# A change to a kernel

A Trainium2 kernel in raw Bass for eight cores. Each change is traced through the code before it is run; then its result is given, and at the end why.

## The inputs

From the reference program:

~~~python
kernel_name = 'mk_sandwich_d1_jaxref_1024_fff1e0'
def setup_inputs(seed: int = 0):
    np.random.seed(seed)
    _w = jnp.asarray
    def _L0_attn_setup():
        import jax, jax.numpy as jnp
        import numpy as np
        DIM_Q = 1024
        DIM_K = 1024
        DIM_V = 1024
        OUT_DIM = 1024
        B, N = (4, 2048)
        def _layer_norm(h, gamma, beta, eps=1e-05):
            mu = jnp.mean(h, axis=-1, keepdims=True)
            var = jnp.mean(jnp.square(h - mu), axis=-1, keepdims=True)
            return (h - mu) * jax.lax.rsqrt(var + eps) * gamma + beta
        key = jax.random.key(seed)
        ks = jax.random.split(key, 8)
        s_in = 1.0 / np.sqrt(DIM_Q)
        s_v = 1.0 / np.sqrt(DIM_V)
        return {'x': jax.random.normal(ks[0], (B, N, DIM_Q), dtype=jnp.float32), 'Wq': jax.random.normal(ks[1], (DIM_Q, DIM_K), dtype=jnp.float32) * s_in, 'Wk': jax.random.normal(ks[2], (DIM_Q, DIM_K), dtype=jnp.float32) * s_in, 'Wv': jax.random.normal(ks[3], (DIM_Q, DIM_V), dtype=jnp.float32) * s_in, 'Wfc': jax.random.normal(ks[4], (DIM_V, OUT_DIM), dtype=jnp.float32) * s_v, 'bfc': jax.random.normal(ks[5], (OUT_DIM,), dtype=jnp.float32) * 0.02, 'gamma': jnp.ones((DIM_V,), dtype=jnp.float32), 'beta': jnp.zeros((DIM_V,), dtype=jnp.float32)}
    _L0_attn_in = _L0_attn_setup()
    def _L0_ffn_setup():
        import jax, jax.numpy as jnp
        import numpy as np
        B, S, D = (8, 4096, 1024)
        E, R, K = (6, 16, 2)
        key = jax.random.key(seed)
        ks = jax.random.split(key, 9)
        sc = 0.02
        return {'x': jax.random.normal(ks[0], (B, S, D), jnp.float32), 'base_W': jax.random.normal(ks[1], (D, D), jnp.float32) * sc, 'base_b': jax.random.normal(ks[2], (D,), jnp.float32) * sc, 'shared_A': jax.random.normal(ks[3], (R, D), jnp.float32) * sc, 'shared_B': jax.random.normal(ks[4], (D, R), jnp.float32) * sc, 'routed_A': jax.random.normal(ks[5], (E, R, D), jnp.float32) * sc, 'routed_B': jax.random.normal(ks[6], (E, D, R), jnp.float32) * sc, 'router_W': jax.random.normal(ks[7], (E, D), jnp.float32) * sc, 'router_b': jax.random.normal(ks[8], (E,), jnp.float32) * sc}
    _L0_ffn_in = _L0_ffn_setup()
    _d = {
        "L0_attn_x": _L0_attn_in["x"],
        "L0_attn_Wq": _L0_attn_in["Wq"],
        "L0_attn_Wk": _L0_attn_in["Wk"],
        "L0_attn_Wv": _L0_attn_in["Wv"],
        "L0_attn_Wfc": _L0_attn_in["Wfc"],
        "L0_attn_bfc": _L0_attn_in["bfc"],
        "L0_attn_gamma": _L0_attn_in["gamma"],
        "L0_attn_beta": _L0_attn_in["beta"],
        "L0_ffn_base_W": _L0_ffn_in["base_W"],
        "L0_ffn_base_b": _L0_ffn_in["base_b"],
        "L0_ffn_shared_A": _L0_ffn_in["shared_A"],
        "L0_ffn_shared_B": _L0_ffn_in["shared_B"],
        "L0_ffn_routed_A": _L0_ffn_in["routed_A"],
        "L0_ffn_routed_B": _L0_ffn_in["routed_B"],
        "L0_ffn_router_W": _L0_ffn_in["router_W"],
        "L0_ffn_router_b": _L0_ffn_in["router_b"],
    }
    _x0 = _d["L0_attn_x"]
    _d["L0_attn_x"] = jax.random.normal(jax.random.fold_in(jax.random.key(seed), 1), (4, 8192, 1024), dtype=_x0.dtype)
    del _x0
    return _d
~~~

## The kernel

This version passes the check below. Parts that the changes do not touch are left out, as marked.

~~~python
import numpy as np
import concourse.bass as bass
import concourse.mybir as mybir
from concourse.bass_utils import run_bass_kernel_spmd
from contextlib import ExitStack
F32 = mybir.dt.float32
BF16 = mybir.dt.bfloat16
AF = mybir.ActivationFunctionType
ALU = mybir.AluOpType
AX = mybir.AxisListType
D = 1024
NCH = 8
SEQ = 8192
NBATCH = 4
NCORE = 8
GQ = 256
NG = 16
KT = 512
NKV = SEQ // KT
EPS = 1e-5
SCALE = 1.0 / 32.0
EXPB = -64.0
RING = 4
PTRING = 8
LAG = 2
XS = 3
XEARLY = 8
XB = 2
YR = 2
EPI_FROM = 4
NDIR = 4
NS = 118
NH = 113
EPI = [[], ["h0"], ["h1"], ["h2"], ["h3"], ["ss"], ["a0"], ["a1"], ["v0"], [],
       ["x0", "a2"], ["n0", "a3"], ["r0", "v1"], ["m0"], ["x1", "t0"],
       ["n1"], ["r1"], ["m1"], ["t1"], ["s"], ["gt"], [], ["w"], ["f0"],
       ["f1", "u0"], [], ["o0", "f2"], ["f3", "u1"], [], ["o1"]]
def kbs_of(g):
    kbs = list(range(g + 1))
    return kbs[::-1] if g % 2 == 1 else kbs
def diag(g, ms):
    return kbs_of(g)[ms // 4] == g
def half(g, ms):
    return diag(g, ms) and ms % 4 >= 2
def x_entries(tiles):
    n = len(tiles)
    out = []
    for k in range(n + 3):
        e = []
        for lag, st in ((3, "pt"), (2, "pb"), (1, "pr"), (0, "pa")):
            if 0 <= k - lag < n:
                e.append((st, 0, tiles[k - lag]))
        out.append(e)
    return out
def w_entries(lo, hi):
    out = []
    for k in range(lo, hi + 1):
        e = []
        if k > lo:
            e.append(("wd", 0, k - 1))
        if k < hi:
            e.append(("ws", 0, k))
        out.append(e)
    return out
def mixed(a, b):
    out, i = [], 0
    for n, e in enumerate(a):
        out.append(e)
        while i < len(b) and i * len(a) < (n + 1) * len(b):
            out.append(b[i])
            i += 1
    return out + b[i:]
WCH = ([("wv", c) for c in range(NCH)] + [("wf", c) for c in range(NCH)]
       + [("bw", c) for c in range(NCH)] + [("lb", 0)])
def prep_of(g):
    sb = lambda *k: x_entries([4 * i + j for i in k for j in range(4)])
    if g < EPI_FROM:
        cut = (0, 0, 5, 13, len(WCH))
        if cut[g] == cut[g + 1]:
            return sb(g + 1)
        if g + 1 >= NDIR:
            return sb(g + 1) + w_entries(cut[g], cut[g + 1])
        return mixed(sb(g + 1), w_entries(cut[g], cut[g + 1]))
    if g == EPI_FROM:
        return sb(5, 6)
    if g + 2 < NG:
        return sb(g + 2)
    return []
def staging():
    items = [(k, c) for c in range(NCH) for k in ("wq", "wk")]
    items += [("x", t) for t in range(4)]
    for g in range(NG):
        if g == EPI_FROM:
            early = len(items)
        for entry in prep_of(g):
            for st, _, n in entry:
                if st == "pa":
                    items.append(("x", n))
                elif st == "ws":
                    items.append(WCH[n])
    slots, before, prev = [], [], []
    for n in range(len(items)):
        slots.append(n % XEARLY if n < early else (n - early) % XS)
        old = [m for m in range(n) if slots[m] == slots[n]]
        before.append(len(old))
        prev.append(old[-1] if old else None)
    return items, early, slots, before, prev
ITEMS, NEARLY, XSLOT, XUSE, XPREV = staging()
NTH = {it: n for n, it in enumerate(ITEMS)}
def schedule():
    out = []
    for c in range(2 * NCH):
        out.append(("pc", 0, c))
    out.append(("A0", 0, 0))
    xe = x_entries(list(range(4)))
    for k in range(8):
        out.append(("A1", 0, k))
        if k < len(xe):
            out.extend(xe[k])
    out.append(("xh", 0, 0))
    for j in range(4):
        out.append(("q", 0, j))
    turns_all = (NG - 1) * len(EPI)
    steps_all = sum(4 * (g + 1) - LAG for g in range(EPI_FROM, NG))
    nturn = nstep = 0
    epi = []
    held = False
    back = list(range(1, NG - 1))
    def rows_back():
        if back and ("ys", back[0], 0) in out[:-24] and (
                "h3", back[0] - 1, 0) in out:
            out.append(("yl", back.pop(0), 0))
    def turn():
        nonlocal held
        for stage, g, _ in epi.pop(0):
            if stage == "a0" and g == 0:
                out.append(("cb", 0, 0))
            out.append((stage, g, 0))
            if stage == "f0":
                held = True
            if stage == "o1":
                held = False
    for g in range(NG):
        m_all = 4 * (g + 1)
        prep = prep_of(g)
        steps = list(range(0 if g == 0 else LAG, m_all))
        npr = len(prep)
        for n, ms in enumerate(steps):
            out.append(("S", g, ms))
            if ms >= 1 and diag(g, ms - 1):
                out.append(("mk", g, ms - 1))
            if ms >= LAG:
                out.append(("AV", g, ms - LAG))
            if g >= EPI_FROM:
                nstep += 1
            rows_back()
            while epi and nturn * steps_all < turns_all * nstep:
                turn()
                nturn += 1
            while (prep and not held
                   and (npr - len(prep)) * len(steps) < npr * (n + 1)):
                out.extend(prep.pop(0))
            if g and n == len(steps) // 2:
                if g + 1 < NG:
                    out.append(("xh", g + 1, 0))
        while held:
            turn()
            nturn += 1
        while prep:
            out.extend(prep.pop(0))
        if g == 0:
            out.append(("xh", 1, 0))
        if g == EPI_FROM - 1:
            out.append(("yl", 0, 0))
        if diag(g, m_all - 1):
            out.append(("mk", g, m_all - 1))
        if g + 1 < NG:
            out.append(("q", g + 1, 0))
        out.append(("AV", g, m_all - 2))
        if g + 1 < NG:
            out.append(("q", g + 1, 1))
        out.append(("AV", g, m_all - 1))
        out.append(("rb", g, 0))
        out.append(("fin", g, 0))
        if g + 1 < NG:
            out.append(("q", g + 1, 2))
            out.append(("q", g + 1, 3))
            for ms in range(LAG):
                out.append(("S", g + 1, ms))
                if ms and diag(g + 1, ms - 1):
                    out.append(("mk", g + 1, ms - 1))
            out.append(("ys", g, 0))
        epi += [[(s, g, 0) for s in turn_] for turn_ in EPI]
    while epi:
        turn()
    return out
ORDER = schedule()
MBASE = [sum(4 * (k + 1) for k in range(g)) for g in range(NG)]
BANKS = ("S0", "S1", "O0", "O1", "O2", "O3", "E0", "E1")
A1_BANKS = ("S0", "S1", "O0", "O1", "O2", "O3", "S0", "S1")
ONE_E = ("q", "h0", "h1", "h2", "h3", "ss", "a0", "a1", "a2", "a3", "t0",
         "t1", "s", "w", "f0", "f1", "f2", "f3", "pt", "rb")
def bank_uses():
    cnt = dict.fromkeys(BANKS, 0)
    use, ebank, turn = {}, {}, 0
    for tag in ORDER:
        stage, g, ms = tag
        if stage == "A0":
            banks = BANKS
        elif stage == "A1":
            banks = [A1_BANKS[ms]]
        elif stage == "S":
            banks = [f"S{(MBASE[g] + ms) % 2}"]
        elif stage == "AV" and ms == 0:
            banks = ["O0", "O1", "O2", "O3"]
        elif stage == "cb":
            banks = ["E0", "E1"]
        elif stage in ONE_E:
            banks = [f"E{turn % 2}"]
            ebank[tag] = turn % 2
            turn += 1
        else:
            banks = []
        for b in banks:
            use[tag + (b,)] = cnt[b]
            cnt[b] += 1
    return use, ebank
USE, EBANK = bank_uses()
def kv_loads():
    cache, used, count = {}, {}, [0] * RING
    loads, where = [], {}
    def slot(kb, future):
        for s, k in cache.items():
            if k == kb:
                return s
        if len(cache) < RING:
            s = len(cache)
        else:
            def nxt(k):
                return future.index(k) if k in future else 10 ** 9
            s = max(cache, key=lambda sl: nxt(cache[sl]))
        cache[s] = kb
        if count[s]:
            loads.append((kb, s, used[s]))
        else:
            assert kb == s < NDIR
        count[s] += 1
        return s
    for g in range(NG):
        kbs = kbs_of(g)
        slot_of = {kb: slot(kb, kbs) for kb in kbs[:RING - 1]}
        for ms in range(4 * (g + 1)):
            kbi, sbi = ms // 4, ms % 4
            if sbi == 0 and kbi + RING - 2 <= g:
                k2 = kbs[kbi + RING - 2]
                slot_of[k2] = slot(k2, kbs[max(0, kbi - 1):])
            s = slot_of[kbs[kbi]]
            where[g, ms] = (s, count[s])
            used[s] = MBASE[g] + ms + 1
    return loads, where
KV_LOADS, KV_AT = kv_loads()
def kv_places():
    av_at = {MBASE[g] + ms + 1: n for n, (st, g, ms) in enumerate(ORDER)
             if st == "AV"}
    pt_at = {ms: n for n, (st, g, ms) in enumerate(ORDER) if st == "pt"}
    at, last = {}, 0
    for kb, s, used in KV_LOADS:
        last = max(last, av_at[used], pt_at[4 * kb + 3])
        at.setdefault(last, []).append((kb, s, used))
    return at
KV_PLACES = kv_places()
MASKS = {}
for _tag in ORDER:
    if _tag[0] == "mk":
        MASKS[_tag[1], _tag[2]] = len(MASKS) + 1
def build():
    nc = bass.Bass("TRN2", target_bir_lowering=False,
                   detect_race_conditions=False,
                   dynamic_dma_scratch_size=8192)
    dr = {}
    def din(name, shape):
        dr[name] = nc.dram_tensor(name, shape, F32, kind="ExternalInput").ap()
    din("xkv", [64, 128, D])
    din("xq", [NG * 2, 128, D])
    for w in ("wqt", "wkt", "wv", "wfc", "basewt"):
        din(w, [NCH, 128, D])
    din("lb", [NH, D])
    din("bfc", [1, D])
    din("gT", [128, NCH])
    din("bT", [128, NCH])
    din("wsm", [D, NS])
    din("rb12", [128, 12])
    din("ident", [128, 128])
    din("masks", [128, 256])
    out = nc.dram_tensor("out", [NG, 2, 128, D], F32,
                         kind="ExternalOutput").ap()
    kscr = nc.dram_tensor("kscr", [NKV, 128, NCH * KT], BF16,
                          kind="Internal").ap()
    yscr = nc.dram_tensor("yscr", [NG, 128, NCH * GQ], BF16,
                          kind="Internal").ap()
    vscr = nc.dram_tensor("vscr", [NKV, 128, 4 * D], BF16,
                          kind="Internal").ap()
    st = ExitStack()
    with st:
        def sb(name, shape, dt):
            return st.enter_context(nc.sbuf_tensor("s_" + name, shape, dt))
        def sem(name):
            return st.enter_context(nc.semaphore(name))
        psS = [st.enter_context(nc.psum_tensor(f"psS{b}", [128, 512], F32))
               for b in range(2)]
        psO = st.enter_context(nc.psum_tensor("psO", [128, 2048], F32))
        psE = st.enter_context(nc.psum_tensor("psE", [128, 1024], F32))
        wa = sb("wa", [128, NCH * D], BF16)
        wv = sb("wv", [128, NCH * D], BF16)
        wfc = sb("wfc", [128, NCH * D], BF16)
        bw = sb("bw", [128, NCH * D], BF16)
        ktile = sb("ktile", [128, RING * NCH * KT], BF16)
        vtile = sb("vtile", [128, RING * 4 * D], BF16)
        xh = sb("xh", [128, YR * NCH * GQ], BF16)
        yb = sb("yb", [128, NCH * GQ], BF16)
        qp = sb("qp", [128, 2 * NCH * GQ], BF16)
        ptb = sb("ptb", [128, PTRING * GQ], BF16)
        acc = sb("acc", [128, 2 * GQ], F32)
        rinv = sb("rinv", [128, GQ], F32)
        tmp = sb("tmp", [128, 512], F32)
        xs = sb("xs", [128, XS * D], F32)
        xb = sb("xb", [128, XB * D], F32)
        av = sb("av", [128, D], F32)
        xn = sb("xn", [128, D], BF16)
        xnT = sb("xnT", [128, 2 * D], BF16)
        xk = sb("xk", [128, 2 * D], BF16)
        ks = sb("ks", [128, 2 * D], BF16)
        hT = sb("hT", [128, NCH * GQ], BF16)
        sq = sb("sq", [128, NCH * GQ], BF16)
        cbc = sb("cbc", [128, D], F32)
        wsm = sb("wsm", [128, NCH * NS], BF16)
        lb = sb("lb", [128, D], BF16)
        identb = sb("identb", [128, 128], BF16)
        masks = sb("masks", [128, 256], BF16)
        onesf = sb("onesf", [128, 128], F32)
        onesb = sb("onesb", [128, 1], BF16)
        gamT = sb("gamT", [128, NCH], F32)
        betT = sb("betT", [128, NCH], F32)
        rb12 = sb("rb12", [128, 12], F32)
        cst = sb("cst", [128, 2], F32)
        st_p = sb("st_p", [128, 2 * 14], F32)
        st_n = sb("st_n", [128, 2 * 14], F32)
        sc_a = sb("sc_a", [128, 32], F32)
        wst = sb("wst", [128, 8], F32)
        lgt = sb("lgt", [128, 2 * NS], F32)
        gsm = sb("gsm", [128, 64], F32)
        wh = sb("wh", [128, 2 * 128], BF16)
        whT = sb("whT", [128, 256], BF16)
        full = {b: sem(f"full_{b}") for b in BANKS}
        free = {b: sem(f"free_{b}") for b in BANKS}
        con = sem("consts")
        small_in = sem("small_in")
        bfc_in = sem("bfc_in")
        xs_in = [sem(f"xs_in{b}") for b in range(XEARLY)]
        xs_free = [sem(f"xs_free{b}") for b in range(XEARLY)]
        wq_rdy = sem("wq_rdy")
        wk_rdy = sem("wk_rdy")
        wsum_rdy = sem("wsum_rdy")
        wgt_rdy = sem("wgt_rdy")
        pst_rdy = sem("pst_rdy")
        prs_rdy = sem("prs_rdy")
        xk_rdy = sem("xk_rdy")
        ks_rdy = sem("ks_rdy")
        vst_out = [sem(f"vst_out{b}") for b in range(2)]
        kst_out = [sem(f"kst_out{b}") for b in range(2)]
        dir_out = [sem(f"dir_out{b}") for b in range(NDIR)]
        k_in = [sem(f"k_in{s}") for s in range(RING)]
        v_in = [sem(f"v_in{s}") for s in range(RING)]
        xh_in = [sem(f"xh_in{b}") for b in range(YR)]
        xb_in = [sem(f"xb_in{b}") for b in range(XB)]
        mask_done = sem("mask_done")
        av_done = sem("av_done")
        acc_done = sem("acc_done")
        y_out = [sem(f"y_out{b}") for b in range(YR)]
        y_in = sem("y_in")
        y_done = sem("y_done")
        h_rdy = sem("h_rdy")
        rh_rdy = sem("rh_rdy")
        ra_rdy = sem("ra_rdy")
        x1_done = sem("x1_done")
        nst_rdy = sem("nst_rdy")
        nrs_rdy = sem("nrs_rdy")
        xn_rdy = sem("xn_rdy")
# ... lines 389 to 394 left out
        def bank_of(b):
            n = int(b[1])
            if b[0] == "S":
                return psS[n][:]
            return (psO if b[0] == "O" else psE)[:, n * 512:(n + 1) * 512]
        def pt_ap(m, lo=0):
            off = (m % PTRING) * GQ
            return ptb[:, off + lo:off + GQ]
        SY, SH, SQ, SA, SX = range(XS, XEARLY)
        EARLY_USES = {b: XSLOT[:NEARLY].count(b) for b in range(XEARLY)}
        def xs_ap(n):
            b = XSLOT[n]
            if b >= XS:
                return {SY: yb[:].bitcast(F32), SH: hT[:].bitcast(F32),
                        SQ: sq[:].bitcast(F32), SA: av[:],
                        SX: xnT[:].bitcast(F32)}[b]
            return xs[:, b * D:(b + 1) * D]
        def staged(n):
            return 16 * (XUSE[n] + 1)
        def xb_ap(g, qb):
            s = (2 * g + qb) % XB
            return xb[:, s * D:(s + 1) * D]
        def xh_tile(t):
            if t // 4 < NDIR:
                return vtile[:, t * D:(t + 1) * D]
            return xk[:, (t % 2) * D:(t % 2 + 1) * D]
        def q_view(g, c, direct=False):
            if direct:
                return ktile[:, g * NCH * KT:(g + 1) * NCH * KT].rearrange(
                    "p (s t c q) -> p s t c q", s=2, t=2, c=NCH)[:, :, 0, c, :]
            o = (g % YR) * NCH * GQ
            return xh[:, o:o + NCH * GQ].rearrange(
                "p (s c q) -> p s c q", s=2, c=NCH)[:, :, c, :]
        def y_view(g, c):
            if g == NG - 1:
                return q_view(g, c)
            return yb[:].rearrange("p (s c q) -> p s c q", s=2,
                                   c=NCH)[:, :, c, :]
        def eb(tag):
            b = EBANK[tag]
            return psE[:, b * 512:(b + 1) * 512], f"E{b}"
        def after(tag, b):
            return USE[tag + (b,)] + 1
        with nc.Block() as block:
            @block.sync
            def _(e):
                seen = set()
                for n, (stage, g, ms) in enumerate(ORDER):
                    sbk = ms // 4
                    cols = slice((ms % 4) * D, (ms % 4 + 1) * D)
                    ring = slice((ms % 2) * D, (ms % 2 + 1) * D)
                    if stage == "pb" and sbk >= NDIR:
                        e.wait_ge(xk_rdy, ms + 1)
                        e.dma_start(out=vscr[sbk][:, cols],
                                    in_=xk[:, ring]).then_inc(
                                        vst_out[ms % 2], 16)
                    elif stage == "pt" and sbk >= NDIR:
                        e.wait_ge(ks_rdy, ms + 1)
                        e.dma_start(out=kscr[sbk][:, cols],
                                    in_=ks[:, ring]).then_inc(
                                        kst_out[ms % 2], 16)
                    elif stage == "pt" and ms % 4 == 3:
                        e.wait_ge(xk_rdy, ms + 1)
                        e.dma_start(
# ... lines 459 to 466 left out
                    elif stage == "xh":
# ... lines 468 to 470 left out
                        if g < NDIR:
                            e.wait_ge(ks_rdy, 4 * g + 3)
                            src = ktile[:, g * NCH * KT:(g + 1) * NCH * KT]
                        else:
                            for b in range(2):
                                e.wait_ge(kst_out[b],
# ... lines 477 to 490 left out
                    elif stage == "yl":
                        e.wait_ge(y_out[g % YR], 16 * (g // YR + 1))
                        if g == 0:
                            e.wait_ge(xs_free[SY], EARLY_USES[SY])
                        else:
                            b = eb(("h3", g - 1, 0))[1]
                            e.wait_ge(full[b], after(("h3", g - 1, 0), b))
                        e.dma_start(out=yb[:], in_=yscr[g]).then_inc(y_in, 16)
                    for kb, s, used in KV_PLACES.get(n, ()):
                        if kb not in seen:
                            seen.add(kb)
                            if kb < NDIR:
                                e.wait_ge(dir_out[kb], 32)
                            else:
                                nst = 16 * 2 * (kb + 1 - NDIR)
                                for b in range(2):
# ... lines 507 to 521 left out
            def _(e):
                srcs = {"wq": "wqt", "wk": "wkt", "wv": "wv", "wf": "wfc",
                        "bw": "basewt", "x": "xkv"}
                def load(n):
                    kind, c = ITEMS[n]
                    if XUSE[n]:
                        e.wait_ge(xs_free[XSLOT[n]], XUSE[n])
                    if kind == "lb":
                        e.dma_start(out=xs_ap(n)[0:NH, :],
                                    in_=dr["lb"]).then_inc(
                                        xs_in[XSLOT[n]], 16)
                    else:
                        e.dma_start(out=xs_ap(n),
                                    in_=dr[srcs[kind]][c]).then_inc(
                                        xs_in[XSLOT[n]], 16)
                def load_behind(m):
                    if m in XPREV:
                        load(XPREV.index(m))
# ... lines 540 to 577 left out
            def _(e):
                e.wait_ge(con, 1)
                for tag in ORDER:
# ... lines 581 to 593 left out
                    elif stage == "A0":
                        for k in range(0, 8, 2):
                            b = BANKS[k]
                            e.wait_ge(full[b], after(tag, b))
                            e.activation(
                                out=wa[:, k * 512:(k + 1) * 512],
                                in_=bank_of(b), func=AF.Copy).then_inc(
                                    free[b], 1)
                    elif stage == "A1" and ms % 2 == 0:
                        b = A1_BANKS[ms]
                        e.wait_ge(full[b], after(tag, b))
# ... lines 605 to 607 left out
                    elif stage == "ws":
                        kind, c = WCH[ms]
                        n = NTH[kind, c]
                        e.wait_ge(xs_in[XSLOT[n]], staged(n))
                        np_ = NH if kind == "lb" else 128
                        if ms >= 4:
                            e.wait_ge(wgt_rdy, ms - 3)
                        dst = {"wv": wv, "wf": wfc, "bw": bw, "lb": lb}[kind]
                        if kind in ("wf", "bw") and c == 0:
                            e.wait_ge(free["S1"],
                                      after(("A1", 0, 7), "S1"))
# ... lines 619 to 640 left out
                    elif stage == "pt":
                        bank, b = eb(tag)
                        e.wait_ge(full[b], after(tag, b))
                        if ms // 4 < NDIR:
                            dst = ktile[:, ms * D:(ms + 1) * D]
                        else:
                            if ms >= 4 * NDIR + 2:
                                e.wait_ge(kst_out[ms % 2],
# ... lines 649 to 656 left out
                    elif stage == "q":
                        bank, b = eb(tag)
                        e.wait_ge(full[b], after(tag, b))
                        if g >= 2 and ms == 0:
                            e.wait_ge(av_done, MBASE[g - 1])
                        o = (g % 2) * NCH * GQ + ms * 512
                        e.activation(out=qp[:, o:o + 512], in_=bank,
                                     func=AF.Copy).then_inc(free[b], 1)
                    elif stage == "S":
                        m = MBASE[g] + ms
                        b = f"S{m % 2}"
                        lo = 128 if half(g, ms) else 0
                        if m >= PTRING:
                            e.wait_ge(av_done, m - PTRING + 1)
# ... lines 671 to 676 left out
                    elif stage in ("h0", "h1", "h2", "h3"):
                        i = int(stage[1])
                        bank, b = eb(tag)
                        if g == 0 and i == 0:
                            e.wait_ge(xs_free[SH], EARLY_USES[SH])
                            e.wait_ge(xs_free[SQ], EARLY_USES[SQ])
# ... lines 683 to 704 left out
                    elif stage in ("v0", "v1"):
# ... lines 706 to 717 left out
                        e.activation(out=sc_a[:, 10 + qb:11 + qb],
                                     in_=sc_a[:, 9:10], func=AF.Exp,
                                     scale=-0.5).then_inc(ra_rdy, 1)
                    elif stage in ("r0", "r1"):
                        qb = int(stage[1])
                        e.wait_ge(nst_rdy, 2 * g + qb + 1)
# ... lines 724 to 728 left out
                        e.activation(out=sc_a[:, 14 + qb:15 + qb],
                                     in_=sc_a[:, 12:13], func=AF.Exp,
                                     scale=-0.5).then_inc(nrs_rdy, 1)
                    elif stage in ("t0", "t1"):
                        qb = int(stage[1])
                        bank, b = eb(tag)
                        if g == 0 and qb == 0:
                            e.wait_ge(xs_free[SX], EARLY_USES[SX])
                        elif qb == 0:
# ... lines 738 to 741 left out
                        e.activation(out=xnT[:, qb * D:(qb + 1) * D],
                                     in_=bank.bitcast(BF16),
                                     func=AF.Copy).then_inc(free[b], 1)
                    elif stage == "gt":
                        e.wait_ge(lg_rdy, g + 1)
                        for qb in range(2):
# ... lines 748 to 753 left out
                    elif stage == "w":
                        bank, b = eb(tag)
                        e.wait_ge(full[b], after(tag, b))
                        e.activation(out=whT[0:NH, :],
                                     in_=bank.bitcast(BF16)[0:NH, 0:256],
                                     func=AF.Copy).then_inc(free[b], 1)
                    elif stage in ("f0", "f1", "f2", "f3"):
                        i = int(stage[1])
                        bank, b = eb(tag)
# ... lines 763 to 784 left out
            def _(e):
# ... lines 786 to 793 left out
                for tag in ORDER:
# ... lines 795 to 804 left out
                    elif stage == "A0":
                        for k in range(1, 8, 2):
                            b = BANKS[k]
                            e.wait_ge(full[b], after(tag, b))
                            e.tensor_copy(
                                out=wa[:, k * 512:(k + 1) * 512],
                                in_=bank_of(b)).then_inc(free[b], 1)
                    elif stage == "A1" and ms % 2 == 1:
                        b = A1_BANKS[ms]
                        e.wait_ge(full[b], after(tag, b))
# ... lines 815 to 817 left out
                    elif stage == "wd":
                        kind, c = WCH[ms]
                        n = NTH[kind, c]
                        np_ = NH if kind == "lb" else 128
                        mean = wst[0:np_, ms % 4:ms % 4 + 1]
                        e.wait_ge(wsum_rdy, ms + 1)
                        if kind == "wf":
# ... lines 825 to 829 left out
                            e.tensor_scalar(
                                out=wfc[:, c * D:(c + 1) * D], in0=xs_ap(n),
                                scalar1=mean, scalar2=gamT[:, c:c + 1],
                                op0=ALU.subtract, op1=ALU.mult).then_inc(
                                    xs_free[XSLOT[n]], 1)
                        else:
                            dst = {"wv": wv, "bw": bw, "lb": lb}[kind]
                            e.tensor_scalar(
# ... lines 838 to 889 left out
                    elif stage == "mk":
                        m = MBASE[g] + ms
                        b = f"S{m % 2}"
                        lo = 128 if ms % 4 >= 2 else 0
                        if m == 0:
                            e.wait_ge(small_in, 16 * 6)
# ... lines 896 to 902 left out
                    elif stage == "AV":
                        m = MBASE[g] + ms
                        b = f"S{m % 2}"
                        lo = 128 if half(g, ms) else 0
                        e.wait_ge(free[b], after(("S", g, ms), b))
                        a = acc[:, (g % 2) * GQ + lo:(g % 2 + 1) * GQ]
                        e.drain()
                        if ms == 0:
# ... lines 911 to 914 left out
                            e.tensor_copy(out=a, in_=pt_ap(m)).then_inc(
                                acc_done, 1)
                        else:
                            e.tensor_add(out=a, in0=a,
                                         in1=pt_ap(m, lo)).then_inc(
# ... lines 920 to 949 left out
                    elif stage in ("a0", "a1", "a2", "a3"):
# ... lines 951 to 953 left out
                        if i == 0:
                            e.wait_ge(rh_rdy, g + 1)
                            e.wait_ge(xs_free[SA], EARLY_USES[SA])
                        if h == 0 and 2 * g + qb:
                            e.wait_ge(ra_rdy, 2 * g + qb)
                        e.wait_ge(full[b], after(tag, b))
# ... lines 960 to 965 left out
                    elif stage in ("x0", "x1"):
# ... lines 967 to 971 left out
                        e.scalar_tensor_tensor(
                            out=xb_ap(g, qb), in0=av[:],
                            scalar=sc_a[:, 10 + qb:11 + qb], in1=xb_ap(g, qb),
                            op0=ALU.mult, op1=ALU.add).then_inc(x1_done, 1)
                    elif stage in ("n0", "n1"):
                        qb = int(stage[1])
                        x = xb_ap(g, qb)
# ... lines 979 to 984 left out
                        e.bn_aggr(out=st_n[:, o + 12:o + 14],
                                  in_=st_n[:, o:o + 12]).then_inc(nst_rdy, 1)
                    elif stage in ("m0", "m1"):
                        qb = int(stage[1])
                        n = 2 * g + qb
# ... lines 990 to 1000 left out
                    elif stage == "s":
# ... lines 1002 to 1004 left out
                        e.tensor_copy(
                            out=lgt[:].rearrange("p (s o) -> p s o", s=2),
                            in_=bank.rearrange("p (s o) -> p s o", s=2)[
                                :, :, 0:NS]).then_inc(free[b], 1)
                    elif stage == "gt":
                        lg = lgt[:].rearrange("p (s o) -> p s o", s=2)
                        v2 = lambda o: gsm[:, o:o + 12].rearrange(
# ... lines 1012 to 1082 left out
            def _(e):
                def claim(tag, b):
                    if USE[tag + (b,)]:
                        e.wait_ge(free[b], USE[tag + (b,)])
                e.wait_ge(con, 1)
                for tag in ORDER:
# ... lines 1089 to 1139 left out
                    elif stage == "q":
                        bank, b = eb(tag)
                        if ms == 0:
                            if g < NDIR:
                                e.wait_ge(ks_rdy, 4 * g + 3)
                            else:
                                e.wait_ge(xh_in[g % YR], 16 * (g // YR + 1))
                            if g == 0:
# ... lines 1148 to 1165 left out
                    elif stage == "S":
                        m = MBASE[g] + ms
                        b = f"S{m % 2}"
                        slot, nth = KV_AT[g, ms]
                        lo = 128 if half(g, ms) else 0
                        if nth == 1:
                            e.wait_ge(ks_rdy, 4 * slot + ms % 4 + 1)
                        else:
                            e.wait_ge(k_in[slot], 16 * (nth - 1))
                        if ms == 0:
# ... lines 1176 to 1188 left out
                    elif stage == "AV":
                        m = MBASE[g] + ms
                        slot, nth = KV_AT[g, ms]
                        last = ms == 4 * (g + 1) - 1
                        lo = 128 if half(g, ms) else 0
                        if nth == 1:
                            e.wait_ge(xk_rdy, 4 * slot + ms % 4 + 1)
                        else:
                            e.wait_ge(v_in[slot], 16 * (nth - 1))
                        sb_ = f"S{m % 2}"
# ... lines 1199 to 1201 left out
                        for c in range(NCH):
                            if ms == 0 and c % 2 == 0:
                                claim(tag, f"O{c // 2}")
                            vo = slot * 4 * D + (ms % 4) * D + c * 128
                            mm = e.matmul(
                                out=psO[:, c * GQ + lo:(c + 1) * GQ],
                                lhsT=vtile[:, vo:vo + 128],
                                rhs=pt_ap(m, lo),
                                start=ms == 0 and c % 2 == 0, stop=last,
                                skip_group_check=True)
                        mm.then_inc(av_done, 1)
# ... lines 1213 to 1219 left out
                    elif stage in ("h0", "h1", "h2", "h3"):
                        i = int(stage[1])
                        bank, b = eb(tag)
                        if i == 0:
                            if g == NG - 1:
                                e.wait_ge(y_done, 4 * (g + 1))
                            else:
                                e.wait_ge(y_in, 16 * (g + 1))
                            e.wait_ge(wgt_rdy, 8)
# ... lines 1229 to 1252 left out
                    elif stage in ("a0", "a1", "a2", "a3"):
# ... lines 1254 to 1267 left out
                        mm.then_inc(full[b], 1)
                    elif stage in ("t0", "t1"):
                        qb = int(stage[1])
                        bank, b = eb(tag)
# ... lines 1272 to 1295 left out
                    elif stage == "w":
# ... lines 1297 to 1305 left out
                        mm.then_inc(full[b], 1)
                    elif stage in ("f0", "f1", "f2", "f3"):
                        i = int(stage[1])
                        qb, h = i // 2, i % 2
# ... lines 1310 to 1329 left out
def _layouts(inputs, core):
    b, p = core // 2, core % 2
    x = np.asarray(inputs["L0_attn_x"], dtype=np.float32)
    xb = x[b].reshape(SEQ // 128, 128, D)
    kv = np.array([4 * s + 2 * u + (p if o == 0 else 1 - p)
                   for s in range(NKV) for u in range(2) for o in range(2)])
    own = np.array([4 * g + 2 * u + p for g in range(NG) for u in range(2)])
# ... lines 1337 to 1346 left out
    return {
# ... lines 1348 to 1363 left out
        "rb12": f32(np.tile(f32(inputs["L0_ffn_router_b"]).reshape(1, 6),
# ... lines 1365 to 1368 left out
def kernel(**inputs):
    nc = build()
    in_maps = [_layouts(inputs, c) for c in range(NCORE)]
    res = run_bass_kernel_spmd(nc, in_maps, core_ids=list(range(NCORE)))
    outp = np.empty((NBATCH, SEQ // 128, 128, D), dtype=np.float32)
    for c in range(NCORE):
        b, p = c // 2, c % 2
        o = np.asarray(res.results[c]["out"]).reshape(NG * 2, 128, D)
        for g in range(NG):
            for u in range(2):
                outp[b, 4 * g + 2 * u + p] = o[2 * g + u]
    return outp.reshape(NBATCH, SEQ, D)
~~~

## The check

Each version is built for the chip and then run in the instruction-level simulator with its race detector on. The run must end, and the outputs must be finite and agree with the reference within bounds. A version can fail by a data race, a semaphore race, a deadlock, NaN or inf, wrong values, a read of memory that it has not written, or a refusal by the build. The simulator fills memory that was never written with NaN and refuses most reads of bytes that still belong to an earlier tile.

## Change 1, to the kernel above

~~~diff
--- before.py
+++ after.py
@@ -33,11 +33,13 @@
 NH = 113
 EPI = [[], ["h0"], ["h1"], ["h2"], ["h3"], ["ss"], ["a0"], ["a1"], ["v0"], [],
        ["x0", "a2"], ["n0", "a3"], ["r0", "v1"], ["m0"], ["x1", "t0"],
-       ["n1"], ["r1"], ["m1"], ["t1"], ["s"], ["gt"], [], ["w"], ["f0"],
+       ["n1"], ["r1"], ["m1"], ["t1"], ["s"], ["gt"], [], [], ["w"], ["f0"],
        ["f1", "u0"], [], ["o0", "f2"], ["f3", "u1"], [], ["o1"]]
 def kbs_of(g):
     kbs = list(range(g + 1))
-    return kbs[::-1] if g % 2 == 1 else kbs
+    if g % 2 == 1:
+        return [g - 1, g] + kbs[:g - 1][::-1]
+    return kbs
 def diag(g, ms):
     return kbs_of(g)[ms // 4] == g
 def half(g, ms):
@@ -185,6 +187,9 @@
         if g + 1 < NG:
             out.append(("q", g + 1, 2))
             out.append(("q", g + 1, 3))
+            if epi:
+                turn()
+                nturn += 1
             for ms in range(LAG):
                 out.append(("S", g + 1, ms))
                 if ms and diag(g + 1, ms - 1):
~~~

### Trace

1. Hunks, in order.
   - `EPI` gains one empty turn before `["w"]`: 30 to 31 lists, so `turns_all` goes from 450 to 465. Only the `ORDER` positions of epilogue stages and the E0/E1 alternation change.
   - `kbs_of` for odd g: `[g, g-1, ..., 0]` becomes `[g-1, g, g-2, ..., 0]`. It touches `diag`, `half`, `MASKS`, `KV_AT`, `KV_LOADS` and the ring slots of `ktile`/`vtile`.
   - `schedule` gains `if epi: turn(); nturn += 1` after q3 of g+1 and before its first S. It moves epilogue stages.

2. Does the new block order break the ring or its assertion `kb == s < NDIR`? g=0 puts 0 in slot 0; g=1 is `[0,1]`, so 1 goes to slot 1; g=2 gives slot 2; g=3 is `[2,3,1,0]`, so 3 goes to slot 3. At g=4, kbi=2, block 4 evicts block 0 (absent from `kbs[1:]`), load `(4, 0, used)`. g=5 is `[4,5,3,2,1,0]`: 4 is cached in slot 0, and 5 evicts block 1, whose next use is further than 2's or 3's. At kbi=2, block 1 evicts 4; at kbi=3, block 0 evicts 5. Each victim is finished, and `KV_PLACES` puts the load after `av_at[used]`. Block 5's `pt` 23 lies in `prep_of(4)`, before g=5. This closes.

3. Are mask and half tiles still coherent? For g=3 the diagonal is ms 4..7, and `half` holds at 6 and 7. ms=0 is never half, so `start=ms == 0` and the first accumulator copy cover the full width. For g=1 the diagonal comes last, ms 7, and `if diag(g, m_all - 1)` emits its `mk` before `AV` 7. `mk` ms-1 always precedes `AV` ms-2 in `ORDER`. The mask arithmetic itself is left out; the printed index logic holds.

4. Where does the extra empty turn land? Bank numbers and use counts come from walking `ORDER` in `bank_uses`, so they follow the shift. An empty list emits nothing. No fault from this hunk.

5. What does the added turn pop in early groups? `epi += ...` runs at the end of every g, g=0 included. Before the change, nothing was popped while g < `EPI_FROM`: `nstep` is 0, so `nturn * steps_all < turns_all * nstep` is 0 < 0, and `held` is False. The new line is not guarded by `EPI_FROM`. At the end of g=0, `epi` is empty. At the end of g=1 it pops `EPI[0]`, an empty list. At the end of g=2 it pops `["h0"]`, so `("h0", 0, 0)` enters `ORDER` there. At the end of g=3 it pops `["h1"]`.

6. What does h0 of g=0 need? On the tensor queue: `e.wait_ge(y_in, 16 * (g + 1))`, which is `y_in >= 16`. The only increment printed is `e.dma_start(out=yb[:], in_=yscr[g]).then_inc(y_in, 16)` under `yl`. `("yl", 0, 0)` is appended under `if g == EPI_FROM - 1`, at the end of g=3. So h0 now stands a whole group earlier than the load it waits for. The second wait, `wgt_rdy` 8, is not the obstacle: `cut` places 13 weight entries by the end of g=2.

7. Can the sync queue run ahead and issue `yl` anyway? It walks `ORDER` too. Between the end of g=2 and `yl` stand the stages of g=3, with `prep_of(3)` = `sb(4)`: tiles 16 to 19, `sbk` 4 = `NDIR`. For tile 16, `pb` makes sync wait `xk_rdy >= 17`, and `pt` makes it wait `ks_rdy >= 17`. Those tiles need tensor work: `pt` is in `ONE_E`, and its drain waits `full[b]` on that E bank. That tensor work is later in the tensor queue than h0. The Trainium skill's TensorE page states that matmuls start and complete in program order; only weight loads are pulled ahead, so nothing passes the blocked h0.

8. The cycle is therefore: PE at h0 waits for `y_in`; sync reaches `yl` only after `ks_rdy` 17; `ks_rdy` 17 needs PE transposes behind h0. Even at `yl`, sync would wait `xs_free[SY]` for all early uses of `yb`, including staging of g=3. No other printed path raises `y_in`.

9. Weighing. The ring order and the empty turn hold on the printed lines. The added turn certainly puts h0 of group 0 ahead of its row load, on every schedule, and the in-order queues then close a cycle in group 3. It is not a build matter, since no printed assertion looks at it, and h0 never reads stale `yb` because it stays blocked. The forecast is a deadlock.

Verdict before the run: it deadlocks (chance of passing: 3 in 100).

### Result

The version deadlocked.

~~~text
DeadlockException: Deadlock detected!
simulate(): machine quiescent with 5 timeline(s) still parked — deadlock:
  Core 0: DVE waits for ACT, ACT waits for DVE.
  Core 0: DVE is stuck at I-5883 (EventSemaphore, just before kernel.py:920): free_S0 (Sem108) is 15 and must be >= 16. ACT I-1447 (Activation, kernel.py:678) would add 1, but comes 8 instructions after I-1439, where ACT is stuck; 259 more instructions would add to it.
  Core 0: ACT is stuck at I-1439 (EventSemaphore, just before kernel.py:693): xs_free4 (Sem131) is 6 and must be >= 8. DVE I-5979 (TensorScalarPtr, kernel.py:842) would add 1, but comes 96 instructions after I-5883, where DVE is stuck; 1 more instruction would add to it.
  Core 0: PL is stuck at I-811 (EventSemaphore, just before kernel.py:539): xs_free5 (Sem132) is 5 and must be >= 6. DVE I-5903 (TensorScalarPtr, kernel.py:887) would add 1, but comes 20 instructions after I-5883, where DVE is stuck; 1 more instruction would add to it.
  Core 0: SP is stuck at I-78 (EventSemaphore, just before kernel.py:453): xk_rdy (Sem141) is 16 and must be >= 17. DVE I-5905 (ISA, kernel.py:894) would add 1, but comes 22 instructions after I-5883, where DVE is stuck; 47 more instructions would add to it.
  Core 0: PE is stuck at I-10976 (EventSemaphore, just before kernel.py:1238): y_in (Sem168) is 0 and must be >= 16. SP I-100 (DMACopy, kernel.py:503) would add 16, but comes 22 instructions after I-78, where SP is stuck; 14 more instructions would add to it.
~~~

## Trying a fix

Steps 5 and 6 found it: the unguarded `if epi:` emits `h0` of group 0 before group 3. PE misses `y_in` (0 of 16); ACT's `h0` wait has `xs_free4`, that is `xs_free[SH]`, at 6 of 8, closing the message's DVE–ACT cycle through `free_S0` (15 of 16).

~~~diff
--- before.py
+++ after.py
@@ -188,5 +188,5 @@
             out.append(("q", g + 1, 2))
             out.append(("q", g + 1, 3))
-            if epi:
+            if epi and g >= EPI_FROM:
                 turn()
                 nturn += 1
~~~

The first extra turn now comes at the end of group 4, after `yl` of group 0 and all early staging, so neither `h0` nor `h1` can precede them. `nturn` still counts it, so the pacing absorbs it, and each later `yl` keeps its lead over `h0`. A new turn may open `held`, but the next group's flush closes it before `q` and `rb`. The risk left is a left-out wait hidden so far, in the masks or the ring under the new block order. Chance of passing: 86 in 100.

The patched version passed the check.

The run confirms the guard cures the deadlock, with the new block order and the empty turn in place; neither hunk was run alone, and the patched version was not run on a chip. The guard gives up the extra turns after groups 1, 2 and 3, the first of them empty, and keeps those after groups 4 to 14.

## Why change 1 failed

The code and the message decide it: in an in-order queue nothing runs past a blocked wait, so whatever a popped stage waits for must be raised by work that no engine holds behind that blocked wait, directly or through other waits. Before the change, `nstep` stayed 0 until `EPI_FROM`, which kept the epilogue behind group 3's staging and `yl`. A chip would hang too, as these are semaphore waits that nothing can meet (not run).

The trace in hindsight. The forecast was right. Steps 5 and 6 decided it. Step 7 is wrong to equate `prep_of(3)` with `sb(4)`: the code returns `sb(4) + w_entries(13, 25)`. Of the 61 early items, eight use slot 4, and two of these, items 52 and 60 (`bw` 0 and `lb`), are staged in group 3, behind the early h0. Step 1's "Only" is too narrow, since `rows_back` ties `yl` to h3 and `held` holds back prep entries, so these can move with the empty turn as well; neither slip changes the forecast. The 450 and 465 turns, the 13 weights, the ring evictions and tiles 16 to 19 recount correctly. The sync queue stopped at the `pb` wait quoted in step 7, so `ks_rdy` in step 8 would have come later. Missed was the ACT and DVE cycle, which the message names first; step 8 noted only the `xs_free[SY]` wait on the sync queue. Both follow from the same early pop. The pass of the patched version leaves the block order and the empty turn, run together, unobjected to in the simulator.

To carry over. When a schedule generator gains an extra pop of queued stages, find the first iteration in which it fires. Check, for every engine's queue, that each wait of the popped stage is met by work that can finish without anything queued behind that wait. Work placed before the stage on every queue is the simple case; later work on another queue also serves if that queue can reach it on its own.
